# A change to a kernel

A Trainium2 kernel in raw Bass. Each change is traced through the code before it is run; then its result is given, and at the end why.

## The inputs

From the reference program:

~~~python
kernel_name = 'mk_decoder_postln_d1_seqx_r4_cb35d7'
~~~

The reference program's inputs, by name, type and shape:

~~~text
x: float32 [4, 1024, 256]
ctx_1024: float32 [4, 64, 256]
L0_attn_W_in: float32 [512, 256]
L0_attn_conv_w: float32 [256, 1, 5]
L0_attn_conv_b: float32 [256]
L0_attn_a_param: float32 [256]
L0_attn_W_out: float32 [256, 256]
L0_attn_ln_w: float32 [256]
L0_attn_ln_b: float32 [256]
L0_xattn_Wq: float32 [256, 256]
L0_xattn_Wk: float32 [256, 256]
L0_xattn_Wv: float32 [256, 256]
L0_xattn_gru_wih: float32 [768, 256]
L0_xattn_gru_whh: float32 [768, 256]
L0_xattn_gru_bih: float32 [768]
L0_xattn_gru_bhh: float32 [768]
L0_xattn_slot_norm_w: float32 [256]
L0_xattn_input_norm_w: float32 [256]
L0_ffn_gate_w: float32 [8, 256]
L0_ffn_expert_w: float32 [8, 256, 256]
~~~

## The kernel

This version passes the check below. Parts that the changes do not touch are left out, as marked.

~~~python
from contextlib import ExitStack
import concourse.bass as bass
from concourse import mybir
ALU = mybir.AluOpType
ACT = mybir.ActivationFunctionType
F32 = mybir.dt.float32
F32R = mybir.dt.float32r
I32 = mybir.dt.int32
AX_X = mybir.AxisListType.X
P = 128
BANK = 512
EPS_LN = 1e-5
EPS_RMS = 1e-6
EPS_ATTN = 1e-6
B = 4
# ... lines 16 to 18 left out
def decoder_layer(nc, x, xT, ctxT, vecs, w_inT, w_outT, wq, wkT, wvT, wihT, whhT, gateT, expertT,
# ... lines 20 to 24 left out
    J = T // BANK
# ... lines 26 to 28 left out
    E = gateT.shape[1]
# ... lines 30 to 44 left out
    with root:
# ... lines 46 to 60 left out
        order = sb("order", [P, E])
# ... lines 62 to 68 left out
            link(eng.tensor_scalar(t.bitcast(I32), v.bitcast(I32), 1, None, ALU.logical_shift_right))
            link(eng.tensor_scalar(y.bitcast(I32), t.bitcast(I32), -1, RSQRT_SEED, ALU.mult, ALU.add))
            for _ in range(3):
                link(eng.tensor_tensor(t, y, y, ALU.mult))
                link(eng.scalar_tensor_tensor(out=t, in0=t, scalar=-0.5, in1=v, op0=ALU.mult, op1=ALU.mult))
                link(eng.scalar_tensor_tensor(out=y, in0=t, scalar=1.5, in1=y, op0=ALU.add, op1=ALU.mult))
        RSQRT_OPS = 12
        class Chain:
            def __init__(self, eng, s, base):
                self.eng, self.s, self.n = eng, s, base
            def __call__(self, ins):
                ins.then_inc(self.s, 1)
                self.n = self.n + 1
                self.eng.wait_ge(self.s, self.n)
        w1_in, w1_hi, w1_lo = sem("w1_in"), sem("w1_hi"), sem("w1_lo")
        x_in, xt_in, x_hi, x_lo = sem("x_in"), sem("xt_in"), sem("x_hi"), sem("x_lo")
        gate_mm, val_mm, gate_ev, val_ev = sem("gate_mm"), sem("val_mm"), sem("gate_ev"), sem("val_ev")
        tap_act, tap_pool, conv = sem("tap_act"), sem("tap_pool"), sem("conv")
        gated, scanned, y_hi, y_lo = sem("gated"), sem("scanned"), sem("y_hi"), sem("y_lo")
        out_mm, res_done, xb_done = sem("out_mm"), sem("res_done"), sem("xb_done")
        ln_chain, x1_ready, x1_saved = sem("ln_chain"), sem("x1_ready"), sem("x1_saved")
        x1_T, x1_ev = sem("x1_T"), sem("x1_ev")
        p1 = ExitStack()
        sb1 = space(p1)
        xF = sb1("x_fm", [P, C, T])
        xs = [sb1("x_fm_hi", [P, C, T], F32R), sb1("x_fm_lo", [P, C, T], F32R)]
        xt = sb1("x_tm", [P, NT, D])
        g = sb1("g", [P, C, T])
        val = sb1("val", [P, C, T + 2 * HALO])
        cv = sb1("cv", [P, C, T])
        tap = sb1("tap", [P, BANK])
        ys = [sb1("y_fm_hi", [P, C, T], F32R), sb1("y_fm_lo", [P, C, T], F32R)]
        wi = [sb1(f"w_in{i}", [P, C, 2 * D], F32R) for i in range(2)]
        wo = [sb1(f"w_out{i}", [P, C, D], F32R) for i in range(2)]
        lw = sb1("ln_w", [P, D])
        lb = sb1("ln_b", [P, D])
        res = sb1("res", [P, TJ, D])
        x1t = sb1("x1_tm", [P, TJ, D])
        sq = sb1("sq", [P, C, BANK])
        st6 = sb1("st6", [P, TJ, 6])
        mv = sb1("mv", [P, TJ, 2])
        ln2 = sb1("ln2", [P, 2, TJ])
        acol = sb1("acol", [P, C])
        spare = sb1("spare", [P, 1])
        raw_wi = res[:].rearrange("p t d -> p (t d)").rearrange("p (c n) -> p c n", c=C)
        raw_wo = x1t[:, 0:C, :]
        GB, VB, OB, TB = 0, 2, 4, 6
# ... lines 116 to 121 stand in the diff
                sp.dma_start(xF[:], xT_v[:, :, 0]).then_inc(x_in, 16)
                sp.dma_start(raw_wi, chunks(w_inT)).then_inc(w1_in, 16)
                sp.dma_start(raw_wo, chunks(w_outT)).then_inc(w1_in, 16)
                sp.dma_start(vec[:], vecs).then_inc(consts_in, 16)
                sp.dma_start(ident[:], ident_in).then_inc(consts_in, 16)
                sp.dma_start(order[:], order_in).then_inc(consts_in, 16)
                sp.dma_start(lw[:], lnw.partition_broadcast(P)).then_inc(consts_in, 16)
                sp.dma_start(lb[:], lnb.partition_broadcast(P)).then_inc(consts_in, 16)
                sp.dma_start(xt[:], x_v[:, 0]).then_inc(xt_in, 16)
# ... lines 131 to 145 stand in the diff
            @block.scalar
            def _(act):
                def split_x(b):
                    act.wait_ge(x_in, 16 * b + 16)
                    if not is_first(b):
                        act.wait_ge(val_mm, J * C * b)
                    act.activation(xs[0][:], xF[:], ACT.Copy).then_inc(x_hi, 1)
                def values(b):
                    for c in range(C):
                        n = C * b + c
                        if not is_first(b):
                            act.wait_ge(y_lo, n - C + 1)
                            act.wait_ge(conv, TAPS * (n - C + 1))
                        for j in range(J):
                            act.wait_ge(gate_mm, J * n + j + 1)
                            act.activation(g[:, c, j * BANK:(j + 1) * BANK], psum[:, GB + j, :],
                                           ACT.Sigmoid).then_inc(gate_ev, 1)
                        for j in range(J):
                            act.wait_ge(val_mm, J * n + j + 1)
                            act.activation(val[:, c, HALO + j * BANK:HALO + (j + 1) * BANK],
                                           psum[:, VB + j, :], ACT.Copy).then_inc(val_ev, 1)
                        act.wait_ge(val_ev, J * n + J)
                        act.activation(cv[:, c, :], val[:, c, 0:T], ACT.Identity, bias=col(c, V_CB),
                                       scale=col(c, 0)).then_inc(tap_act, 1)
                        for j in range(J):
                            if not (is_first(b) and c == 0 and j == 0):
                                act.wait_ge(tap_pool, J * n + j)
                            act.activation(tap[:], val[:, c, K - 1 + j * BANK:K - 1 + (j + 1) * BANK],
                                           ACT.Copy, scale=col(c, K - 1)).then_inc(tap_act, 1)
                def split_y(b):
                    for c in range(C):
                        act.wait_ge(scanned, C * b + c + 1)
                        if not is_first(b):
                            act.wait_ge(out_mm, NT * b)
                        act.activation(ys[0][:, c, :], g[:, c, :], ACT.Copy).then_inc(y_hi, 1)
                def new_slots(b):
                    for j in range(J):
                        m = J * b + j
                        if not is_first(b):
                            act.wait_ge(s_lo, J * b)
                        for t in range(TJ):
                            i = NT * b + TJ * j + t
                            act.wait_ge(x1_T, i + 1)
                            act.activation(snew[:, j, :, t * P:(t + 1) * P],
                                           psum[:, TB + t % 2, 0:D].rearrange("p (c t) -> p c t", c=C),
                                           ACT.Copy).then_inc(x1_ev, 1)
                        act.wait_ge(x1_ev, NT * b + TJ * (j + 1))
                        act.activation(slots[0][:, :, b, j * BANK:(j + 1) * BANK], snew[:, j, :, :],
                                       ACT.Copy).then_inc(s_hi, 1)
                        if not (is_first(b) and j == 0):
                            act.wait_ge(ssum_done, m)
                        act.activation(sq[:], snew[:, j, :, :], ACT.Square).then_inc(sq_done, 1)
                act.wait_ge(w1_in, 32)
                act.activation(wi[0][:], raw_wi, ACT.Copy).then_inc(w1_hi, 1)
                act.activation(wo[0][:], raw_wo, ACT.Copy).then_inc(w1_hi, 1)
                act.wait_ge(consts_in, 80)
                act.activation(acol[:], vec[:, :, V_A], ACT.Tanh).then_inc(consts_set, 1)
# ... lines 203 to 217 stand in the diff
                def split_x(b):
                    pool.wait_ge(x_hi, b + 1)
                    pool.tensor_tensor(xs[1][:], xF[:], xs[0][:].bitcast(F32), ALU.subtract).then_inc(x_lo, 1)
                def values(b):
                    for c in range(C):
                        for j in range(J):
                            n = C * b + c
                            pool.wait_ge(tap_act, (J + 1) * n + 2 + j)
                            part = cv[:, c, j * BANK:(j + 1) * BANK]
                            pool.tensor_tensor(part, part, tap[:], ALU.add).then_inc(tap_pool, 1)
                    for c in range(C):
                        pool.wait_ge(conv, TAPS * (C * b + c + 1))
                        pool.tensor_tensor(cv[:, c, :], cv[:, c, :], g[:, c, :], ALU.mult).then_inc(gated, 1)
                def split_y(b):
                    for c in range(C):
                        pool.wait_ge(y_hi, C * b + c + 1)
                        pool.tensor_tensor(ys[1][:, c, :], g[:, c, :], ys[0][:, c, :].bitcast(F32),
                                           ALU.subtract).then_inc(y_lo, 1)
                def add_bias(b):
                    for j in range(J):
                        pool.wait_ge(res_done, NT * b + TJ * (j + 1))
                        part = xt[:, j * TJ:(j + 1) * TJ, :]
                        bias = lb[:].rearrange("p (a d) -> p a d", a=1).broadcast_to([P, TJ, D])
                        pool.tensor_tensor(part, part, bias, ALU.add).then_inc(xb_done, 1)
                def new_slots(b):
                    for j in range(J):
                        m = J * b + j
                        pool.wait_ge(s_hi, m + 1)
                        cols = slice(j * BANK, (j + 1) * BANK)
                        pool.tensor_tensor(slots[1][:, :, b, cols], snew[:, j, :, :],
                                           slots[0][:, :, b, cols].bitcast(F32), ALU.subtract).then_inc(s_lo, 1)
                        pool.wait_ge(sq_done, m + 1)
                        pool.tensor_tensor(rstd[:, b, cols], sq[:, 0, :], sq[:, 1, :],
                                           ALU.add).then_inc(ssum_done, 1)
                pool.memset(mean_r[:].bitcast(F32), 1.0 / D).then_inc(consts_set, 1)
                pool.memset(ones_r[:].bitcast(F32), 1.0).then_inc(consts_set, 1)
                pool.memset(val[:, :, 0:HALO], 0.0).then_inc(consts_set, 1)
                pool.memset(val[:, :, HALO + T:], 0.0).then_inc(consts_set, 1)
                pool.memset(epsc[:, 0:1], EPS_RMS).then_inc(consts_set, 1)
# ... lines 257 to 272 stand in the diff
            def _(pe):
                def project(b):
                    pe.wait_ge(x_hi, b + 1)
                    pe.wait_ge(x_lo, b + 1)
                    for c in range(C):
                        n = C * b + c
                        for bank, done, free, at in ((GB, gate_mm, gate_ev, c * P), (VB, val_mm, val_ev, D + c * P)):
                            for j in range(J):
                                if not (is_first(b) and c == 0):
                                    pe.wait_ge(free, J * (n - 1) + j + 1)
                                todo = [(k, w, d) for k in range(C) for w, d in PASSES]
                                for i, (k, w, d) in enumerate(todo):
                                    last = pe.matmul(psum[:, bank + j, :], wi[w][:, k, at:at + P],
                                                     xs[d][:, k, j * BANK:(j + 1) * BANK],
                                                     start=i == 0, stop=i == len(todo) - 1)
                                last.then_inc(done, 1)
                def output(b):
                    pe.wait_ge(y_hi, C * b + C)
                    pe.wait_ge(y_lo, C * b + C)
                    for t in range(NT):
                        if not (is_first(b) and t < 2):
                            pe.wait_ge(res_done, NT * b + max(t - 1, 0))
                        todo = [(k, w, d) for k in range(C) for w, d in PASSES]
                        for i, (k, w, d) in enumerate(todo):
                            last = pe.matmul(psum[:, OB + t % 2, 0:D], ys[d][:, k, t * P:(t + 1) * P],
                                             wo[w][:, k, :], start=i == 0, stop=i == len(todo) - 1)
                        last.then_inc(out_mm, 1)
                    for j in range(J):
                        pe.wait_ge(x1_ready, J * b + j + 1)
                        for t in range(TJ):
                            i = TJ * j + t
                            if not (is_first(b) and i < 2):
                                pe.wait_ge(x1_ev, NT * b + max(i - 1, 0))
                            for c in range(C):
                                last = pe.transpose(psum[:, TB + t % 2, c * P:(c + 1) * P],
                                                    x1t[:, t, c * P:(c + 1) * P], ident[:])
                            last.then_inc(x1_T, 1)
                pe.wait_ge(consts_in, 80)
                pe.wait_ge(w1_hi, 2)
                pe.wait_ge(w1_lo, 2)
                project(0)
                project(1)
                output(0)
                with pe.Fori(2, B) as b:
                    project(b)
                    output(b - 1)
                output(B - 1)
            @block.vector
            def _(dve):
# ... lines 322 to 387 left out
                with dve.Fori(2, B) as b:
# ... lines 389 to 417 left out
        with nc.Block() as block:
            @block.sync
            def _(sp):
                sp.dma_start(cx[:], chunks(ctxT)).then_inc(ctx_in, 16)
                sp.dma_start(whh_r[:], chunks(whhT)).then_inc(w2_in, 16)
                for w, src in ((wk_r, wkT), (wv_r, wvT), (wq_r, wq), (wih_r, wihT)):
                    sp.dma_start(w[:], chunks(src)).then_inc(ctx_in, 16)
# ... lines 425 to 484 left out
                dve.wait_ge(ctx_rs, 1)
                for c in range(C):
                    dve.scalar_tensor_tensor(out=cn[:, c, :], in0=cx[:, c, :], scalar=col(c, V_IN), in1=crs[:],
                                             op0=ALU.mult, op1=ALU.mult).then_inc(ctx_n, 1)
                for c in range(C):
                    dve.wait_ge(v_mm, c + 1)
                    for h in range(2):
                        dve.tensor_copy(vd[:, c, :, h, :],
                                        psum[:, 3 + c, 0:B * M].rearrange("p (b m) -> p b m", b=B)).then_inc(v_ev, 1)
                for c in range(C):
                    dve.wait_ge(fold_mm, c + 1)
                    dve.tensor_scalar(fraw[:, c, :], psum[:, 1 + c, 0:B * M], col(c, V_SN), SCALE,
                                      ALU.mult, ALU.mult).then_inc(fold_ev, 1)
                dve.wait_ge(wh_hi, 1)
                dve.tensor_tensor(wh[1][:], whh_r[:], wh[0][:].bitcast(F32), ALU.subtract).then_inc(wh_lo, 1)
                for c in range(C):
                    for h in range(2):
                        dve.wait_ge(fold_hi, 2 * c + h + 1)
                        dve.tensor_tensor(fold[1][:, c, :, h, :], fraw[:, c, :].rearrange("p (b m) -> p b m", b=B),
                                          fold[0][:, c, :, h, :].bitcast(F32), ALU.subtract).then_inc(fold_lo, 1)
                for b in range(B):
                    for h in range(2):
                        i = 2 * b + h
                        part = slice(h * HG, (h + 1) * HG)
                        dve.wait_ge(vp_hi, i + 1)
                        dve.tensor_tensor(vp[1][:, b, part], psum[:, 4 + i % 4, 0:HG],
                                          vp[0][:, b, part].bitcast(F32), ALU.subtract).then_inc(vp_lo, 1)
        prep.close()
        score_mm, scaled, topped, exped, inverted = (
            sem("score_mm"), sem("scaled"), sem("topped"), sem("exped"), sem("inverted"))
        stack_hi, stack_lo, d_mm, d_ln, d_rd = sem("stack_hi"), sem("stack_lo"), sem("d_mm"), sem("d_ln"), sem("d_rd")
        attn_done, at_hi, at_lo = sem("attn_done"), sem("at_hi"), sem("at_lo")
        r_mm, hn_mm, xn_mm, z_mm = sem("r_mm"), sem("hn_mm"), sem("xn_mm"), sem("z_mm")
        r_act, z_act, n_act, t_dve, t2_dve = sem("r_act"), sem("z_act"), sem("n_act"), sem("t_dve"), sem("t2_dve")
        d_pool, e_dve, s_dve = sem("d_pool"), sem("e_dve"), sem("s_dve")
        ss_hi, ss_lo, ss_mm, ss_ln, rstd_done = (
            sem("ss_hi"), sem("ss_lo"), sem("ss_mm"), sem("ss_ln"), sem("rstd_done"))
        tmp = ExitStack()
        sb4 = space(tmp)
        rb, tb, nb, zb, db = (sb4(n, [P, C, BANK]) for n in ("rb", "tb", "nb", "zb", "db"))
        sc = sb4("sc", [P, T])
        stack = sb4("stack", [P, T], F32R)
        rd = sb4("rd", [P, T])
        an = sb4("an", [P, T])
        at = [sb4(f"at{i}", [P, T], F32R) for i in range(2)]
        ssp = [sb4("ss_hi_t", [P, T], F32R), sb4("ss_lo_t", [P, T], F32R)]
        sq2 = sb4("sq2", [P, J, C, BANK])
# ... lines 532 to 539 stand in the diff
            @block.tensor
            def _(pe):
                def scores(k, b):
                    pe.wait_ge(s_hi, J * k + J)
                    pe.wait_ge(s_lo, J * k + J)
                    if not (known(k) and k == 0):
                        pe.wait_ge(d_ln, k)
                    for j in range(J):
                        todo = [(c, w, d) for c in range(C) for w, d in PASSES]
                        for i, (c, w, d) in enumerate(todo):
                            last = pe.matmul(psum[:, S_B + j, :], fold[w][:, c, b].rearrange("p h m -> p (h m)"),
                                             slots[d][:, c, b, blk(j)], start=i == 0, stop=i == len(todo) - 1)
                        last.then_inc(score_mm, 1)
                def sums(k):
                    pe.wait_ge(stack_lo, k + 1)
                    for j in range(J):
                        last = pe.matmul(psum[:, S_B + j, :], ones_r[:], stack[:, blk(j)], start=True, stop=True)
                    last.then_inc(d_mm, 1)
                def mean_squares(f):
                    pe.wait_ge(ss_lo, f + 1)
                    if not (known(f) and f == 0):
                        pe.wait_ge(ss_ln, f)
                    for j in range(J):
                        for d in range(2):
                            last = pe.matmul(psum[:, Q_B + j, :], mean_r[:], ssp[d][:, blk(j)],
                                             start=d == 0, stop=d == 1)
                    last.then_inc(ss_mm, 1)
                def unit(k, b, q):
                    j, c = q // C, q % C
                    u = U * k + q
                    first = known(k) and k == 0 and q == 0
                    def hidden(gate):
                        return [(wh[w][:, i, gate * D + c * P:gate * D + (c + 1) * P], slots[d][:, i, b, blk(j)])
                                for i in range(C) for w, d in PASSES]
                    def update(gate):
                        return [(vp[w][:, b, gate * D + c * P:gate * D + (c + 1) * P], at[b % 2][:, blk(j)])
                                for w in range(2)]
                    def run(bank, pairs, done, start=True, stop=True):
                        for i, (w, d) in enumerate(pairs):
                            last = pe.matmul(psum[:, bank, :], w, d, start=start and i == 0,
                                             stop=stop and i == len(pairs) - 1)
                        if stop:
                            last.then_inc(done, 1)
                    if not first:
                        pe.wait_ge(r_act, u)
                    run(R_B, hidden(0), r_mm, stop=False)
                    if q == 0:
# ... lines 587 to 597 left out
                def step(k, b):
                    if not known(k) or k + 1 < STEPS:
                        scores(k + 1, (b + 1) % B)
                    unit(k, b, 0)
                    unit(k, b, 1)
                    if not known(k) or k + 1 < STEPS:
                        sums(k + 1)
                    unit(k, b, 2)
                    if not known(k) or k + 3 < STEPS:
                        mean_squares(k + 3)
                    unit(k, b, 3)
# ... lines 609 to 615 left out
                for b in range(B):
                    step(b, b)
                with pe.Fori(1, ITERS - 1) as it:
                    for b in range(B):
                        step(B * it + b, b)
                for b in range(B):
                    step(B * (ITERS - 1) + b, b)
            @block.scalar
            def _(act):
                def split_sums(f, b):
                    act.wait_ge(ssum_done, J * f + J)
                    if not (known(f) and f == 0):
# ... lines 628 to 658 left out
                def finish(k, b, j):
                    act.wait_ge(s_dve, U * k + C * (j + 1))
                    act.activation(slots[0][:, :, b, blk(j)], snew[:, j, :, :], ACT.Copy).then_inc(s_hi, 1)
                    if not known(k) or k + B < STEPS:
                        act.activation(sq2[:, j, :, :], snew[:, j, :, :], ACT.Square).then_inc(sq_done, 1)
                def step(k, b):
                    last = known(k) and k + 1 >= STEPS
                    r_gate(k, 0)
                    if not last:
                        exponentials(k + 1)
                    if not known(k) or k + 2 < STEPS:
                        rms(k + 2, (b + 2) % B)
                    nz_gates(k, 0)
                    if not known(k) or k + 3 < STEPS:
                        split_sums(k + 3, (b + 3) % B)
                    r_gate(k, 1)
                    nz_gates(k, 1)
                    if not last:
                        normaliser(k + 1)
                    r_gate(k, 2)
                    if not last:
                        attention_hi(k + 1, b + 1)
                    nz_gates(k, 2)
                    r_gate(k, 3)
                    finish(k, b, 0)
                    nz_gates(k, 3)
                    finish(k, b, 1)
# ... lines 686 to 693 left out
                for b in range(B):
                    step(b, b)
                with act.Fori(1, ITERS - 1) as it:
                    for b in range(B):
                        step(B * it + b, b)
                for b in range(B):
                    step(B * (ITERS - 1) + b, b)
            @block.gpsimd
            def _(pool):
# ... lines 703 to 711 left out
                def finish(k, b, j):
# ... lines 713 to 716 left out
                    if not known(k) or k + B < STEPS:
# ... lines 718 to 720 left out
                def step(k, b):
                    for q in range(U):
                        difference(k, b, q)
                    for j in range(J):
                        finish(k, b, j)
                for b in range(B):
                    step(b, b)
                with pool.Fori(1, ITERS - 1) as it:
                    for b in range(B):
                        step(B * it + b, b)
                for b in range(B):
                    step(B * (ITERS - 1) + b, b)
            @block.vector
            def _(dve):
# ... lines 735 to 780 left out
                def step(k, b):
                    last = known(k) and k + 1 >= STEPS
                    if not last:
                        tops(k + 1, (b + 1) % B)
                    candidate(k, 0)
                    if not last:
                        weights(k + 1)
                    mix(k, 0)
                    if not known(k) or k + 3 < STEPS:
                        split_sums(k + 3, (b + 3) % B)
                    candidate(k, 1)
                    mix(k, 1)
                    if not last:
                        attention(k + 1)
                    candidate(k, 2)
                    if not last:
                        attention_lo(k + 1, b + 1)
                    mix(k, 2)
                    candidate(k, 3)
                    mix(k, 3)
# ... lines 801 to 806 left out
                for b in range(B):
                    step(b, b)
                with dve.Fori(1, ITERS - 1) as it:
                    for b in range(B):
                        step(B * it + b, b)
                for b in range(B):
                    step(B * (ITERS - 1) + b, b)
# ... lines 814 to 819 left out
        x2_T, x2_hi, x2_lo, g_mm, route, e_mm = (
            sem("x2_T"), sem("x2_hi"), sem("x2_lo"), sem("g_mm"), sem("route"), sem("e_mm"))
        acc, out_ready, out_saved = sem("acc"), sem("out_ready"), sem("out_saved")
        p3 = ExitStack()
        sb5 = space(p3)
        ew = [sb5(f"w_expert{i}", [P, C, E * D], F32R) for i in range(2)]
        gw = [sb5(f"w_gate{i}", [P, C, E], F32R) for i in range(2)]
        ew_raw = sb5("w_expert_raw", [P, C, E * D])
        gw_raw = sb5("w_gate_raw", [P, C, E])
# ... lines 829 to 838 left out
        sel = sb5("sel", [P, 2, 2, E])
        mx = sb5("mx", [P, 2, 2])
        spare3 = sb5("spare3", [P, 1])
        EP = E * D // BANK
        LN3_OPS = 2 + RSQRT_OPS
        T1, T2, EB = 0, 2, 4
        def group(b, j):
            if j + 1 < J:
                return b, j + 1
            return None if known(b) and b + 1 == B else (b + 1, 0)
# ... lines 849 to 853 left out
        def per_sequence(eng, step):
            step(0)
            with eng.Fori(1, B - 1) as b:
                step(b)
            step(B - 1)
        with nc.Block() as block:
            @block.sync
            def _(sp):
                def load(b, j):
                    sp.dma_start(x1g[:, j], x1_v[:, b, j * TJ:(j + 1) * TJ]).then_inc(x1_in3, 16)
                load(0, 0)
                sp.dma_start(gw_raw[:], chunks(gateT)).then_inc(w3_in, 16)
                sp.dma_start(ew_raw[:], chunks(expertT)).then_inc(w3_in, 16)
                def step(b):
                    for j in range(J):
                        i = J * b + j
                        g_ = group(b, j)
                        if g_:
                            sp.wait_ge(x1_in3, 16 * i + 16)
                            if not (known(b) and i == 0):
                                sp.wait_ge(w_done, TJ * i)
                            load(*g_)
                        sp.wait_ge(out_ready, i + 1)
                        sp.dma_start(out_v[:, b, j * TJ:(j + 1) * TJ], og[:, j]).then_inc(out_saved, 16)
                for b in range(B):
                    step(b)
                sp.wait_ge(out_saved, 16 * J * B)
            @block.gpsimd
            def _(pool):
                def step(b):
                    for j in range(J):
                        i = J * b + j
                        if not (known(b) and b == 0):
                            pool.wait_ge(u_T, TJ * (i - 1))
                        pool.tensor_tensor(ub[:, j], slots[0][:, :, b, blk(j)].bitcast(F32),
                                           slots[1][:, :, b, blk(j)].bitcast(F32), ALU.add).then_inc(u_done, 1)
                per_sequence(pool, step)
            @block.scalar
            def _(act):
                def split(b, j, t):
                    n = TJ * (J * b + j) + t
                    act.wait_ge(x2_T, n + 1)
                    if not (known(n) and n < 2):
# ... lines 897 to 903 left out
                def step(b):
                    for j in range(J):
                        for t in range(TJ):
                            nxt = nexttile(b, j, t)
                            if nxt:
                                split(*nxt)
                per_sequence(act, step)
            @block.tensor
            def _(pe):
                def slots_T(b, j, t):
# ... lines 914 to 917 left out
                    if not (known(n) and n < 2):
# ... lines 919 to 923 left out
                def x2_transpose(b, j, t):
# ... lines 925 to 928 left out
                    if not (known(n) and n < 2):
# ... lines 930 to 935 left out
                def gate(b, j, t):
# ... lines 937 to 939 left out
                    for i, (c, w, d) in enumerate(todo):
                        last = pe.matmul(psum[:, T2 + t % 2, D:D + E], x2s[d][:, t % 2, c, :], gw[w][:, c, :],
                                         start=i == 0, stop=i == len(todo) - 1)
                    last.then_inc(g_mm, 1)
                def expert(b, j, t, pairs):
                    n = TJ * (J * b + j) + t
                    for p in pairs:
                        if not (known(n) and n == 0):
                            pe.wait_ge(acc, E * (n - 1) + 2 * p + 2)
# ... lines 949 to 959 left out
                def step(b):
                    for j in range(J):
                        nxt = group(b, j)
                        for t in range(TJ):
                            if nxt and t < 2:
                                slots_T(*nxt, 2 * t)
                                slots_T(*nxt, 2 * t + 1)
                            tile = nexttile(b, j, t)
                            if tile:
                                x2_transpose(*tile)
                            expert(b, j, t, range(EP // 2))
                            if tile:
                                gate(*tile)
                            expert(b, j, t, range(EP // 2, EP))
                per_sequence(pe, step)
            @block.vector
            def _(dve):
                def residual(b, j, t):
                    i = J * b + j
                    n = TJ * i + t
                    if t == 0:
                        dve.wait_ge(x1_in3, 16 * i + 16)
                        if not (known(i) and i == 0):
                            dve.wait_ge(x2_done, i)
                    dve.wait_ge(u_T, n + 1)
                    dve.tensor_tensor(wg[:, t, :], psum[:, T1 + t % 2, 0:D], x1g[:, j, t, :],
                                      ALU.add).then_inc(w_done, 1)
                def statistics(link, src):
                    for t in range(TJ):
                        last = dve.bn_stats(st3[:, t, :], src[:, t, :])
                    link(last)
                    dve.memset(spare3[:], 0.0)
                    for t in range(TJ):
                        last = dve.bn_aggr(mv3[:, t, :], st3[:, t, :])
                    link(last)
                    rsqrt_steps(dve, link, mv3[:, :, 1], ln3[:, 0, :], ln3[:, 1, :], EPS_LN)
                def front_statistics(b, j):
                    i = J * b + j
                    dve.wait_ge(w_done, TJ * i + TJ)
                    statistics(Chain(dve, front_chain, LN3_OPS * i), wg)
                def front_x2(b, j):
                    i = J * b + j
                    for t in range(TJ):
                        last = dve.tensor_scalar(x2g[:, j, t, :], wg[:, t, :], mv3[:, t, 0:1], ln3[:, 0, t:t + 1],
                                                 ALU.subtract, ALU.mult)
                    last.then_inc(x2_done, 1)
                def split(b, j, t):
                    n = TJ * (J * b + j) + t
                    dve.wait_ge(x2_hi, n + 1)
                    dve.tensor_tensor(x2s[1][:, t % 2], psum[:, T2 + t % 2, 0:D].rearrange("p (c t) -> p c t", c=C),
                                      x2s[0][:, t % 2].bitcast(F32), ALU.subtract).then_inc(x2_lo, 1)
                def choose(b, j, t):
                    n = TJ * (J * b + j) + t
                    link = Chain(dve, route, 4 * n)
                    s, v = sel[:, t % 2], mx[:, t % 2]
                    scores = psum[:, T2 + t % 2, D:D + E]
                    dve.wait_ge(g_mm, n + 1)
                    link(dve.reduce_max(v[:, 0:1], scores, AX_X))
                    link(dve.scalar_tensor_tensor(out=s[:, 0, :], in0=scores, scalar=v[:, 0:1], in1=order[:],
# ... lines 1019 to 1027 stand in the diff
                        dve.scalar_tensor_tensor(
                            out=yg[:, t, :], in0=psum[:, EB + e // 2, (e % 2) * D:(e % 2 + 1) * D],
                            scalar=sel[:, t % 2, 1, e:e + 1], in1=yg[:, t, :] if e else x2g[:, j, t, :],
                            op0=ALU.mult, op1=ALU.add).then_inc(acc, 1)
                def back(b, j):
                    i = J * b + j
                    dve.wait_ge(acc, E * TJ * (i + 1))
                    statistics(Chain(dve, back_chain, LN3_OPS * i), yg)
                    if not (known(b) and b == 0):
                        dve.wait_ge(out_saved, 16 * (i - 1))
                    for t in range(TJ):
                        last = dve.tensor_scalar(og[:, j, t, :], yg[:, t, :], mv3[:, t, 0:1], ln3[:, 0, t:t + 1],
                                                 ALU.subtract, ALU.mult)
                    last.then_inc(out_ready, 1)
                dve.wait_ge(w3_hi, 1)
                dve.tensor_tensor(gw[1][:], gw_raw[:], gw[0][:].bitcast(F32), ALU.subtract).then_inc(w3_lo, 1)
                dve.wait_ge(w3_hi, 2)
                dve.tensor_tensor(ew[1][:], ew_raw[:], ew[0][:].bitcast(F32), ALU.subtract).then_inc(w3_lo, 1)
                for t in range(TJ):
                    residual(0, 0, t)
                front_statistics(0, 0)
                front_x2(0, 0)
                split(0, 0, 0)
                choose(0, 0, 0)
                def step(b):
                    for j in range(J):
                        nxt = group(b, j)
                        for t in range(TJ):
                            if nxt and t < 2:
                                residual(*nxt, 2 * t)
                                residual(*nxt, 2 * t + 1)
                            if nxt and t == 2:
                                front_statistics(*nxt)
                                front_x2(*nxt)
# ... lines 1062 to 1069 stand in the diff
_NAMES = ['x', 'xT', 'ctxT', 'vecs', 'w_inT', 'w_outT', 'wq', 'wkT', 'wvT', 'wihT', 'whhT', 'gateT', 'expertT',
          'lnw', 'lnb', 'ident', 'order']
def kernel(x, ctx_1024, L0_attn_W_in, L0_attn_conv_w, L0_attn_conv_b, L0_attn_a_param, L0_attn_W_out, L0_attn_ln_w,
           L0_attn_ln_b, L0_xattn_Wq, L0_xattn_Wk, L0_xattn_Wv, L0_xattn_gru_wih, L0_xattn_gru_whh,
           L0_xattn_gru_bih, L0_xattn_gru_bhh, L0_xattn_slot_norm_w, L0_xattn_input_norm_w, L0_ffn_gate_w,
           L0_ffn_expert_w):
    import numpy as np
    import concourse.bacc as bacc
    from concourse import mybir
    from concourse.bass_utils import run_bass_kernel_spmd
    x_, ctx_ = np.asarray(x), np.asarray(ctx_1024)
    d = x_.shape[-1]
    rows = x_.reshape(-1, d)
    vecs = np.concatenate(
        [np.asarray(L0_attn_conv_w).reshape(d, -1)]
        + [np.asarray(v).reshape(-1, d).T for v in (L0_attn_conv_b, L0_attn_a_param, L0_xattn_slot_norm_w,
                                                    L0_xattn_input_norm_w, L0_xattn_gru_bih, L0_xattn_gru_bhh)],
        axis=1).reshape(2, 128, -1).transpose(1, 0, 2)
    experts = np.asarray(L0_ffn_expert_w)
    n_exp = experts.shape[0]
    arrays = {
        'x': rows, 'xT': rows.T, 'ctxT': ctx_.reshape(-1, d).T, 'vecs': vecs,
        'w_inT': np.asarray(L0_attn_W_in).T, 'w_outT': np.asarray(L0_attn_W_out).T,
        'wq': np.asarray(L0_xattn_Wq), 'wkT': np.asarray(L0_xattn_Wk).T, 'wvT': np.asarray(L0_xattn_Wv).T,
        'wihT': np.asarray(L0_xattn_gru_wih).T, 'whhT': np.asarray(L0_xattn_gru_whh).T,
        'gateT': np.asarray(L0_ffn_gate_w).T,
        'expertT': experts.transpose(2, 0, 1).reshape(d, -1),
        'lnw': np.asarray(L0_attn_ln_w), 'lnb': np.asarray(L0_attn_ln_b),
        'ident': np.eye(128, dtype=np.float32),
        'order': np.tile(np.arange(n_exp, 0, -1, dtype=np.float32), (128, 1)),
    }
    nc = bacc.Bacc("TRN2", target_bir_lowering=False, num_devices=1)
    maps, args = {}, []
    for name in _NAMES:
        a = np.ascontiguousarray(arrays[name])
        maps[f"in_{name}"] = a
        args.append(nc.dram_tensor(f"in_{name}", a.shape, mybir.dt.from_np(a.dtype), kind="ExternalInput").ap())
    out = nc.dram_tensor("out_0", rows.shape, mybir.dt.float32, kind="ExternalOutput").ap()
    x1 = nc.dram_tensor("x1_scratch", rows.shape, mybir.dt.float32, kind="Internal").ap()
    decoder_layer(nc, *args, out, x1)
    r = run_bass_kernel_spmd(nc, [maps], core_ids=[0])
    return r.results[0]["out_0"].reshape(x_.shape)
~~~

## The check

Each version is built for the chip and then run in the instruction-level simulator with its race detector on. The run must end, and the outputs must be finite and agree with the reference within bounds. A version can fail by a data race, a semaphore race, a deadlock, NaN or inf, wrong values, a read of memory that it has not written, or a refusal by the build. The simulator fills memory that was never written with NaN and refuses most reads of bytes that still belong to an earlier tile.

## Change 1, to the kernel above

~~~diff
--- before.py
+++ after.py
@@ -116,6 +116,8 @@
         TAPS = K - 2
         def is_first(b):
             return isinstance(b, int) and b == 0
+        def known(k):
+            return isinstance(k, int)
         with nc.Block() as block:
             @block.sync
             def _(sp):
@@ -131,15 +133,18 @@
                 def save_block(b, j):
                     sp.wait_ge(x1_ready, J * b + j + 1)
                     sp.dma_start(x1_v[:, b, j * TJ:(j + 1) * TJ], x1t[:]).then_inc(x1_saved, 16)
-                def load(b):
+                def load_fm(b):
                     sp.wait_ge(x_lo, b)
                     sp.dma_start(xF[:], xT_v[:, :, b]).then_inc(x_in, 16)
+                def load_tm(b):
                     save_block(b - 1, 0)
                     save_block(b - 1, 1)
                     sp.dma_start(xt[:], x_v[:, b]).then_inc(xt_in, 16)
-                load(1)
-                with sp.Fori(2, B) as b:
-                    load(b)
+                load_fm(1)
+                with sp.Fori(1, B - 1) as b:
+                    load_fm(b + 1)
+                    load_tm(b)
+                load_tm(B - 1)
                 save_block(B - 1, 0)
                 save_block(B - 1, 1)
                 sp.wait_ge(x1_saved, 16 * J * B)
@@ -203,15 +208,18 @@
                 split_x(0)
                 act.wait_ge(consts_set, 7)
                 values(0)
+                split_x(1)
                 split_y(0)
                 def step(b):
-                    split_x(b)
                     values(b)
+                    if not known(b) or b + 1 < B:
+                        split_x(b + 1)
                     split_y(b)
                     new_slots(b - 1)
                 step(1)
-                with act.Fori(2, B) as b:
+                with act.Fori(2, B - 1) as b:
                     step(b)
+                step(B - 1)
                 new_slots(B - 1)
             @block.gpsimd
             def _(pool):
@@ -257,16 +265,19 @@
                 pool.memset(epsc[:, 1:2], EPS_ATTN).then_inc(consts_set, 1)
                 split_x(0)
                 values(0)
+                split_x(1)
                 split_y(0)
                 def step(b):
-                    split_x(b)
                     values(b)
+                    if not known(b) or b + 1 < B:
+                        split_x(b + 1)
                     add_bias(b - 1)
                     split_y(b)
                     new_slots(b - 1)
                 step(1)
-                with pool.Fori(2, B) as b:
+                with pool.Fori(2, B - 1) as b:
                     step(b)
+                step(B - 1)
                 add_bias(B - 1)
                 new_slots(B - 1)
             @block.tensor
@@ -532,8 +543,6 @@
         small = sb4("small", [P, 4])
         LOW = slice(M, P)
         R_B, HN_B, XN_B, Z_B, S_B, Q_B = 0, 1, 2, 3, 4, 6
-        def known(k):
-            return isinstance(k, int)
         def blk(j):
             return slice(j * BANK, (j + 1) * BANK)
         with nc.Block() as block:
@@ -1019,9 +1028,11 @@
                                                   op0=ALU.is_ge, op1=ALU.mult))
                     link(dve.reduce_max(v[:, 1:2], s[:, 0, :], AX_X))
                     link(dve.tensor_scalar(s[:, 1, :], s[:, 0, :], v[:, 1:2], None, ALU.is_equal))
-                def combine(b, j, t):
+                def combine(b, j, t, experts):
                     n = TJ * (J * b + j) + t
-                    for e in range(E):
+                    if t == 0 and 0 in experts and not (known(n) and n == 0):
+                        dve.wait_ge(out_ready, J * b + j)
+                    for e in experts:
                         dve.wait_ge(e_mm, EP * n + e // 2 + 1)
                         if e:
                             dve.wait_ge(acc, E * n + e)
@@ -1062,8 +1073,10 @@
                             tile = nexttile(b, j, t)
                             if tile:
                                 split(*tile)
+                            combine(b, j, t, range(E // 2))
+                            if tile:
                                 choose(*tile)
-                            combine(b, j, t)
+                            combine(b, j, t, range(E // 2, E))
                         back(b, j)
                 per_sequence(dve, step)
         p3.close()
~~~

### Trace

1. Hunks in order.
- Phase 1 gains `known`; the later definition is removed.
- Sync: `load` becomes `load_fm` (xF, x_lo, x_in) and `load_tm` (x1_ready, x1t saves, xt, xt_in). The loop is `Fori(1, B - 1)` with a tail.
- Scalar: `split_x(b + 1)` moves ahead of `split_y(b)` (xF, xs[0], x_in, val_mm, x_hi). The loop is `Fori(2, B - 1)` plus `step(B - 1)`.
- Pool: the same move (xF, xs, x_hi, x_lo).
- Phase 3 vector: `combine` takes `experts` and gains a wait on out_ready. `choose` moves between the two halves (sel, mx, yg, PSUM banks 2 to 7, acc, e_mm, route).

2. Names and trip counts. `known` stands in the function body before both later uses, at the same nesting, so phases 2 and 3 still see it. B is 4.
- Sync runs fm(1); trip b=1 does fm(2), tm(1); trip b=2 does fm(3), tm(2); then tm(3) and the saves of block 3. xF gets blocks 0 to 3 once each, xt also, and x1 gets eight saves.
- Scalar and pool run `split_x` for 0, 1, then 2 in step(1), 3 in the single loop trip b=2, and none in step(3), since 4 < 4 is false.
- Values runs for 0 to 3. The counts close.

3. Can fm(b+1) overwrite xF while it is read? `sp.wait_ge(x_lo, b)` inside `load_fm` gets b+1, so fm(2) waits for x_lo 2. Pool raises that at the end of `split_x(1)`, after waiting `x_hi` 2, which the scalar read of xF raised. Both readers are finished. fm(3) needs x_lo 3, likewise. The scalar waits for x_in 32, 48, 64, and each load is issued only after the earlier one was consumed, so no two in-flight DMAs fill one count, the hazard the Trainium skill's DMA page warns of. Closed.

4. Can the earlier `split_x` overwrite xs while PE projects? `act.wait_ge(val_mm, J * C * b)` has J=2 and C=2 (D fills two 128-chunks): 4 for block 1, 8 for block 2, 12 for block 3. The value group is the last of project(b-1) for each c, and the Trainium skill's TensorE page states that matmuls complete in program order, so gate matmuls are covered too. Pool writes xs[1] only after x_hi, which follows that wait. Pool's previous read of xs[0] is covered because x_in for the new block needs x_lo for the old. Closed.

5. Does the new order close a cycle in phase 1?
- Block 1: scalar `split_x(1)` needs x_in 32 (fm(1) after x_lo 1) and val_mm 4 (project(0), whose evictions are in values(0)). Pool follows on x_hi 2. Then project(1) can start; its second chunk needs evictions from scalar values(1), which follow split_y(0), which waits on scanned from the scan of block 0. Nothing there needs project(1) complete.
- Block 2: `split_x(2)` sits after values(1) and needs val_mm 8, complete before output(0) begins on PE. x_in 48 needs only x_lo 2. Pool `split_x(2)` then precedes add_bias(0), and nothing in scalar split_x(2) waits on add_bias(0).
- Block 3: fm(3) follows tm(1), which is save(0,0), save(0,1). Those need x1_ready 1 and 2, hence add_bias(0) and new_slots(0), both in step(1), while split_x(3) is in step(2). Save(1,*) comes after fm(3), whose x_lo 3 is raised in step(1). No cycle among the printed engines. The vector order is left out.

6. Other phase 1 buffers: g, cv, val and tap keep their own waits in `values`; split_y still waits `out_mm` NT*b before ys. `split_x(b)` remains before values(b), so no ordering carried by its val_mm wait is lost. xt is still loaded after the two saves of the block before. Closed.

7. Phase 3, expert halves. Four banks from EB=4 hold two experts each, so E is at most 8; with D=256 and E=8, EP=4. `combine(..., range(0,4))` needs e_mm up to 4n+2, pairs 0 and 1. PE runs `expert(range(EP // 2))`, the same pairs, before gate of the next tile. Does choose then stall? It needs g_mm, and gate follows pairs 0,1; gate needs the split, already issued on the vector queue. The second half needs pairs 2,3, after gate. PE expert waits `acc` of tile n-1, all raised before. For E=4 the halves are pair 0 and pair 1, same result. No deadlock.

8. What ordering did choose provide before combine? After `back`, the next combine at t=0 writes yg[:,0], which back's tensor_scalar reads. choose's four chained waits used to stand between. Now `dve.wait_ge(out_ready, J * b + j)` stands there: for group 1 it waits 1, group 2 waits 2, group 7 waits 7. back(i) increments once per group on its last instruction, so after group i-1 the count is exactly i. The skip for n=0 is right, as no back ran. Closed, and reachable: the same engine issued that back earlier.

9. sel, mx and accumulation. choose(t+1) writes slot (t+1)%2; combine(t) reads slot t%2. The slot's earlier reader, combine(t-1), is finished because combine(t) at e=1 waits acc E*n+1. combine(t) e=0 reads sel written by choose(t), whose last link waited on route. Second half at e=4 waits acc E*n+4, so the yg read-modify-write stays ordered across choose. x2g read at e=0 is ordered through x2_done, the PE transpose and x2_hi in split.

10. PSUM: does the later choose read T2 while PE writes that bank? PE's x2_transpose(t+2), the next writer of bank T2+t%2, comes after expert(t) all pairs, whose last wait is acc E*(t-1)+8. That is combine(t-1)'s second half, which is issued after choose(t) with its waits. So choose(t) has read its bank. x2_transpose's own waits are left out and are not needed for this. Gate(t+1) writes the bank choose(t-1) read, older still. Expert banks are guarded by `acc` 2p+2. Closed.

11. Weighing. No fault was found. The riskiest new access is yg's overwrite at t=0 directly after back, closed by the out_ready wait; next is T2 read by the delayed choose, closed by expert's acc wait. The residue is the left-out vector order in phase 1. Forecast: it passes.

Verdict before the run: it passes the check (chance of passing: 85 in 100).

### Result

The version passed the check.

## Why change 1 passed

A near version failed with a data race:

~~~text
RaceCondition: Single-core race (core 0)
WRITE(y_group) without proper synchronization with prior op READ(y_group) which is DVE instruction #1608, but this WRITE is only synchronized with DVE instructions through #1607.
Prior Instruction I-8237 : DVE TensorScalarPtr wait:S[out_saved]>=80 out=[dt.float32@out_group_set:[[2048, 128], [1, 256]]] in=[dt.float32@y_group_set:[[1024, 128], [1, 256]], dt.float32@mv3_set:[[8, 128], [1, 1]], dt.float32@ln3_set:[[8, 128], [1, 1]]] op0=AluOpType.subtract reverse0=False op1=AluOpType.mult reverse1=False apply_transpose=False is_tensor_scalar_addr=False is_scalar_tensor_tensor=False is_tensor_tensor_scan=False negate_second_output=False 
[cut]
~~~

From that version to this one (the hunks that bear on the fault; 5 others are left out):

~~~diff
--- before.py
+++ after.py
@@ -1022,4 +1031,6 @@
                 def combine(b, j, t, experts):
                     n = TJ * (J * b + j) + t
+                    if t == 0 and 0 in experts and not (known(n) and n == 0):
+                        dve.wait_ge(out_ready, J * b + j)
                     for e in experts:
                         dve.wait_ge(e_mm, EP * n + e // 2 + 1)
~~~

The riskiest place is `yg` at a group boundary. `back` ends with tensor_scalar instructions reading `yg[:, t, :]`, and the next group's `combine` at t=0 overwrites `yg[:, 0]`. Before the change the `choose` of the next tile stood between them, and its four `link` waits covered the earlier vector work. With `choose` moved between the halves, `dve.wait_ge(out_ready, J * b + j)` covers it: after the back of group i-1 the count is i.

The near version lacked that line. Its message names a WRITE(y_group) against the tensor_scalar carrying `S[out_saved]>=80`. As `16 * (i - 1)` is 80 at i=6, this is the back of group 6, so the write is likely `combine` for group 7, e=0.

Earlier groups were covered by another route. `residual(*nxt, 0)` waits on `x1_in3`, and sync issues that load only after its wait on `out_ready` for the group just finished. For group 7 `group` returns None, so no residual runs. The deciding rule comes from the message: vector queue order alone does not order this write after that read. The phase 1 moves are closed by `x_lo`, `x_in` and `val_mm`.

The trace in hindsight. The forecast was right, and step 8 decided it: it found the `yg` overwrite and recounted `out_ready` as 1, 2 and 7 correctly. Step 8 left out that the `x1_in3` wait in `residual` already covered every group but the last, so the new wait is essential only for group 7. Step 5 rested in part on left-out vector lines of phase 1, and step 9's `x2g` ordering on left-out PE and scalar lines. The pass settles both doubts for the simulator; a run on a chip is not run.

To carry over. When a chain of waits is moved from between a buffer's last reader and its next writer on the same vector queue, check which wait still covers that pair at each group boundary, especially the last group, where prefetch work that happened to order it is skipped.
